# Ring depth, pipeline lead distances and loop unroll of the raw-Bass relational GNN pipeline, with row normalisation placed on ScalarE alone

A Trainium2 kernel in raw Bass, reviewed for correctness before it was run.

## The reference

~~~python
import numpy as np
import jax
import jax.numpy as jnp
def _softmax(x, axis=-1):
    return jax.nn.softmax(x, axis=axis)
def _gelu(x):
    return jax.nn.gelu(x, approximate=True)
def _silu(x):
    return jax.nn.silu(x)
def _sigmoid(x):
    return jax.nn.sigmoid(x)
def _layernorm(x, axis=-1, eps=1e-05):
    m = jnp.mean(x, axis=axis, keepdims=True)
    v = jnp.var(x, axis=axis, keepdims=True)
    return (x - m) / jnp.sqrt(v + eps)
def _scatter_add(tgt, idx, src, axis=0):
    return tgt.at[idx].add(src)
def _segment_sum(src, seg, n):
    return jax.ops.segment_sum(src, seg, n)
kernel_name = 'mk_adj_preln_d1_adj_r2_c89a44'
def setup_inputs(seed: int=0):
    np.random.seed(seed)
    _w = jnp.asarray
    def _rec_inputs():
        import jax
        import jax.numpy as jnp
        _gk = jax.random.key(seed)
        x = -0.001547 + 1.001 * jax.random.normal(jax.random.fold_in(_gk, 1), (128, 128, 128), jnp.float32)
        _a = jax.random.bernoulli(jax.random.fold_in(_gk, 2), 0.125, (128, 128, 128))
        _a = jnp.logical_or(_a, jnp.eye(128, dtype=bool))
        adj = _a.astype(jnp.int32)
        _nm = jnp.ones((128, 128), dtype=bool)
        nodemask = jnp.where(_nm, 1.0, 0.0).astype(jnp.float32)
        return (x, adj, nodemask)
    x, adj, nodemask = _rec_inputs()
    def _L0_gnn_setup():
        import jax, jax.numpy as jnp
        import numpy as np
        D_MODEL = 128
        NUM_REL = 40
        def _direction(x, W, Wg, b, bg, adj, rel_ids):
            h = x @ W.T
            g = h @ Wg.T
            vals = (h[:, :, None, :] + b) * jax.nn.sigmoid(g[:, :, None, :] + bg)
            onehot = (adj[..., None] == rel_ids).astype(h.dtype)
            return jnp.einsum('bnmr,bmrd->bnd', onehot, vals)
        key = jax.random.key(seed)
        ks = jax.random.split(key, 16)
        B, N, d = (2, 256, D_MODEL)
        s = 0.02
        inp = {'node': jax.random.normal(ks[0], (B, N, d), dtype=jnp.float32), 'node_mask': jnp.ones((B, N), dtype=jnp.float32), 'adj_mat': jax.random.randint(ks[1], (B, N, N), 0, 41, dtype=jnp.int32), 'W_fwd': jax.random.normal(ks[2], (d, d), dtype=jnp.float32) * s, 'W_bwd': jax.random.normal(ks[3], (d, d), dtype=jnp.float32) * s, 'W_loop': jax.random.normal(ks[4], (d, d), dtype=jnp.float32) * s, 'Wg_fwd': jax.random.normal(ks[5], (d, d), dtype=jnp.float32) * s, 'Wg_bwd': jax.random.normal(ks[6], (d, d), dtype=jnp.float32) * s, 'Wg_loop': jax.random.normal(ks[7], (d, d), dtype=jnp.float32) * s, 'b_fwd': jax.random.normal(ks[8], (NUM_REL - 1, d), dtype=jnp.float32) * s, 'b_bwd': jax.random.normal(ks[9], (NUM_REL - 1, d), dtype=jnp.float32) * s, 'b_loop': jax.random.normal(ks[10], (1, d), dtype=jnp.float32) * s, 'bg_fwd': jax.random.normal(ks[11], (NUM_REL - 1, d), dtype=jnp.float32) * s, 'bg_bwd': jax.random.normal(ks[12], (NUM_REL - 1, d), dtype=jnp.float32) * s, 'bg_loop': jax.random.normal(ks[13], (1, d), dtype=jnp.float32) * s}
        return inp
    _L0_gnn_all = _L0_gnn_setup()
    _L0_gnn_in = {k: v for k, v in _L0_gnn_all.items() if k in ('W_fwd', 'W_bwd', 'W_loop', 'Wg_fwd', 'Wg_bwd', 'Wg_loop', 'b_fwd', 'b_bwd', 'b_loop', 'bg_fwd', 'bg_bwd', 'bg_loop')}
    del _L0_gnn_all
    return {'x': x, 'adj': adj, 'nodemask': nodemask, 'L0_gnn_W_fwd': _L0_gnn_in['W_fwd'], 'L0_gnn_W_bwd': _L0_gnn_in['W_bwd'], 'L0_gnn_W_loop': _L0_gnn_in['W_loop'], 'L0_gnn_Wg_fwd': _L0_gnn_in['Wg_fwd'], 'L0_gnn_Wg_bwd': _L0_gnn_in['Wg_bwd'], 'L0_gnn_Wg_loop': _L0_gnn_in['Wg_loop'], 'L0_gnn_b_fwd': _L0_gnn_in['b_fwd'], 'L0_gnn_b_bwd': _L0_gnn_in['b_bwd'], 'L0_gnn_b_loop': _L0_gnn_in['b_loop'], 'L0_gnn_bg_fwd': _L0_gnn_in['bg_fwd'], 'L0_gnn_bg_bwd': _L0_gnn_in['bg_bwd'], 'L0_gnn_bg_loop': _L0_gnn_in['bg_loop']}
def reference(x, adj, nodemask, L0_gnn_W_fwd, L0_gnn_W_bwd, L0_gnn_W_loop, L0_gnn_Wg_fwd, L0_gnn_Wg_bwd, L0_gnn_Wg_loop, L0_gnn_b_fwd, L0_gnn_b_bwd, L0_gnn_b_loop, L0_gnn_bg_fwd, L0_gnn_bg_bwd, L0_gnn_bg_loop):
    import jax
    import jax.numpy as jnp
    def _L0_gnn_ref(node, node_mask, adj_mat, W_fwd, W_bwd, W_loop, Wg_fwd, Wg_bwd, Wg_loop, b_fwd, b_bwd, b_loop, bg_fwd, bg_bwd, bg_loop):
        import jax, jax.numpy as jnp
        import numpy as np
        D_MODEL = 128
        NUM_REL = 40
        def _direction(x, W, Wg, b, bg, adj, rel_ids):
            h = x @ W.T
            g = h @ Wg.T
            vals = (h[:, :, None, :] + b) * jax.nn.sigmoid(g[:, :, None, :] + bg)
            onehot = (adj[..., None] == rel_ids).astype(h.dtype)
            return jnp.einsum('bnmr,bmrd->bnd', onehot, vals)
        rels = jnp.arange(2, NUM_REL + 1, dtype=adj_mat.dtype)
        rel1 = jnp.array([1], dtype=adj_mat.dtype)
        adj_t = jnp.swapaxes(adj_mat, -1, -2)
        out = _direction(node, W_fwd, Wg_fwd, b_fwd, bg_fwd, adj_mat, rels)
        out = out + _direction(node, W_bwd, Wg_bwd, b_bwd, bg_bwd, adj_t, rels)
        out = out + _direction(node, W_loop, Wg_loop, b_loop, bg_loop, adj_t, rel1)
        return jax.nn.relu(out)
    h = jnp.maximum(_layernorm(x, axis=-1), 0.0)
    x = x + _L0_gnn_ref(h, nodemask, adj, L0_gnn_W_fwd, L0_gnn_W_bwd, L0_gnn_W_loop, L0_gnn_Wg_fwd, L0_gnn_Wg_bwd, L0_gnn_Wg_loop, L0_gnn_b_fwd, L0_gnn_b_bwd, L0_gnn_b_loop, L0_gnn_bg_fwd, L0_gnn_bg_bwd, L0_gnn_bg_loop)
    return x
_drawn_inputs = setup_inputs
def setup_inputs(seed=0):
    import zlib
    import numpy as np
    out = dict(_drawn_inputs(seed))
    spreads = {}
    factors = {'L0_gnn_Wg_loop': 8.0, 'L0_gnn_bg_loop': 8.0}
    for name, (base, spread) in spreads.items():
        noise = np.random.default_rng([zlib.crc32(name.encode()), seed]).standard_normal(out[name].shape)
        drawn = base * np.exp(spread * noise) if base else spread * noise
        out[name] = jnp.asarray(drawn.astype(out[name].dtype))
    for name, factor in factors.items():
        out[name] = (out[name] * factor).astype(out[name].dtype)
    return out
~~~

## The kernel before

This version passed the check below.

~~~python
from contextlib import ExitStack
import numpy as np
import concourse.bass as bass
from concourse import mybir
FP32, FP32R, BF16, INT32 = mybir.dt.float32, mybir.dt.float32r, mybir.dt.bfloat16, mybir.dt.int32
ALU = mybir.AluOpType
ACT = mybir.ActivationFunctionType
AX = mybir.AxisListType
EPS = 1e-5
GROUP = 4
CHUNK = 2
SLOTS = 4
UNROLL = 4
REL_BLOCK = 3
def build(nc, x, adj, W_fwd, W_bwd, W_loop, Wg_fwd, Wg_bwd, Wg_loop,
          b_fwd, b_bwd, b_loop, bg_fwd, bg_bwd, bg_loop, out):
    B, N, D = x.shape
    NREL = b_fwd.shape[0]
    assert N == 128 and D == 128 and B % (GROUP * CHUNK) == 0 and NREL % REL_BLOCK == 0
    GROUPS = B // GROUP
    CHUNKS = GROUPS // CHUNK
    GC = GROUP * D
    CG = GROUP * CHUNK
    CC = CG * D
    STATS, COEF, NORM, HT, PROD = 8, 6, 4, 2, 1
    LOOP_FROM = SLOTS
    LOOP_TO = LOOP_FROM + (GROUPS - STATS - LOOP_FROM) // UNROLL * UNROLL
    assert LOOP_TO > LOOP_FROM
    LOAD_AHEAD = 6
    ctx = ExitStack()
    with ctx:
        def sb(name, shape, dt=FP32):
            return ctx.enter_context(nc.sbuf_tensor(name, shape, dt))
        def sem(name):
            return ctx.enter_context(nc.semaphore(name))
        SIDE = max(B * D, 2 * NREL * D + 36 * D)
        x_all = sb("x_all", [128, SIDE])
        adj_all = sb("adj_all", [128, SIDE], INT32)
        xn = sb("xn", [128, SLOTS, GC])
        hT_hi = sb("hT_hi", [128, SLOTS, GC], FP32R)
        hT_lo = sb("hT_lo", [128, SLOTS, GC], FP32R)
        gate = sb("gate", [128, SLOTS, GC])
        vals = sb("vals", [128, SLOTS, GC])
        mask = sb("mask", [128, SLOTS, GROUP * N])
        stats = sb("stats", [128, 2, CG, 6])
        sum_neg = sb("sum_neg", [128, CG])
        diff = sb("diff", [128, CG])
        diff_sq = sb("diff_sq", [128, CG])
        squares = sb("squares", [128, CG])
        var4 = sb("var4", [128, CG])
        mean_neg = sb("mean_neg", [128, 2, CG])
        var_eps = sb("var_eps", [128, 2, CG])
        rstd = sb("rstd", [128, 2, CG])
        shift = sb("shift", [128, 2, CG])
        minus_half = sb("minus_half", [128, CG])
        minus_half_1 = minus_half[:, 0:1]
        ident = sb("ident", [128, 128])
        ones = sb("ones", [128, 1])
        w_raw = sb("w_raw", [128, 2, 128])
        w_gT = sb("w_gT", [128, 128])
        w_hi = sb("w_hi", [128, 2 * D], FP32R)
        w_lo = sb("w_lo", [128, 2 * D], FP32R)
        w_loop = sb("w_loop", [128, 2, D])
        ones_b = sb("ones_b", [128, 128], BF16)
        bias_rows = sb("bias_rows", [128, 2, 2 * D], BF16)
        bias_in = sb("bias_in", [3, 2, D])
        part = [sb(f"part{n}", [3, 2 * D], BF16) for n in range(3)]
        rest = [sb(f"rest{n}", [3, 2 * D]) for n in range(2)]
        mix = [sb(f"mix{n}", [3, 2 * D]) for n in range(2)]
        junk = sb("junk", [128, 2, CC], BF16)
        dist = sb("dist", [128, CHUNKS])
        dist_sum = sb("dist_sum", [1, 1])
        flag = sb("flag", [1, 1], INT32)
        psum = ctx.enter_context(nc.psum_tensor("psum", [128, 8 * 512], FP32))
        bank = [psum[:, n * 512:n * 512 + 512] for n in range(8)]
        hT_ps, agg_ps = bank[0:2], bank[6:8]
        prod_ps = [psum[:, n * 1024:n * 1024 + 1024].rearrange("p (g a d) -> p g a d", g=GROUP, a=2)
                   for n in (1, 2)]
        x_loaded = [sem(f"x_loaded{n}") for n in range(2)]
        adj_loaded = [sem(f"adj_loaded{n}") for n in range(2)]
        w_loaded = sem("w_loaded")
        bias_loaded = sem("bias_loaded")
        const_ready = sem("const_ready")
        half_ready = sem("half_ready")
        w_turned = sem("w_turned")
        w_copied = sem("w_copied")
        bias_step = sem("bias_step")
        stat_step = sem("stat_step")
        var_step = sem("var_step")
        stats_ready = sem("stats_ready")
        rstd_ready = sem("rstd_ready")
        coef_ready = sem("coef_ready")
        normed = sem("normed")
        normed_dve = sem("normed_dve")
        turned = sem("turned")
        hi_ready = sem("hi_ready")
        hT_ready = sem("hT_ready")
        prod_ready = sem("prod_ready")
        w_split = sem("w_split")
        gate_ready = sem("gate_ready")
        vals_ready = sem("vals_ready")
        mask_ready = sem("mask_ready")
        summed = sem("summed")
        out_ready = sem("out_ready")
        stored = sem("stored")
        dist_ready = sem("dist_ready")
        dist_total = sem("dist_total")
        flag_step = sem("flag_step")
        flag_ready = sem("flag_ready")
        adj_f32 = adj_all[:, :].bitcast(FP32)
        TABLE = NREL * D
        room = {"x": 0, "a": 0}
        def view(side, cols):
            base = x_all[:, :] if side == "x" else adj_f32
            at = room[side]
            room[side] += cols
            assert room[side] <= SIDE
            return base[:, at:at + cols]
        DIRS = (("fwd", W_fwd, Wg_fwd), ("bwd", W_bwd, Wg_bwd))
        b_tab = [view("x", TABLE) for _ in DIRS]
        bg_tab = [view("a", TABLE) for _ in DIRS]
        RB = REL_BLOCK * D
        g_x, g_xn, g_hT, g_adjf, g_adjT, g_out = (view("x", D) for _ in range(6))
        g_vals = [view("x", RB) for _ in range(2)] + [view("x", D)]
        g_P = view("x", 3 * D)
        b_loop_tab = view("x", D)
        g_W = view("x", 3 * D)
        g_gatein = [view("a", RB) for _ in range(2)] + [view("a", D)]
        g_gate = [view("a", RB) for _ in range(2)] + [view("a", D)]
        g_mask = [view("a", RB) for _ in range(2)] + [view("a", D)]
        g_G = view("a", 3 * D)
        bg_loop_tab = view("a", D)
        g_C = view("a", 3 * D)
        g_wraw = view("a", 4 * D)
        g_wgT = view("a", 2 * D)
        g_adj = sb("g_adj", [128, N], INT32)
        g_stats = sb("g_stats", [128, 6])
        g_moments = sb("g_moments", [128, 2])
        g_var = sb("g_var", [128, 1])
        g_rstd = sb("g_rstd", [128, 1])
        rel_int = sb("rel_int", [128, NREL], INT32)
        rel_id = sb("rel_id", [128, NREL])
        BLOCKS = NREL // REL_BLOCK
        UNITS = 2 * BLOCKS
        tab_loaded = sem("tab_loaded")
        rel_made = sem("rel_made")
        g_setup = sem("g_setup")
        g_w_turned = sem("g_w_turned")
        g_loaded = sem("g_loaded")
        g_stat_step = sem("g_stat_step")
        g_rstd_ready = sem("g_rstd_ready")
        g_normed = sem("g_normed")
        g_turned = sem("g_turned")
        g_hT_ready = sem("g_hT_ready")
        g_prod = sem("g_prod")
        g_PG = sem("g_PG")
        g_in_ready = sem("g_in_ready")
        g_gate_ready = sem("g_gate_ready")
        g_val_step = sem("g_val_step")
        g_vals_ready = sem("g_vals_ready")
        g_summed = sem("g_summed")
        l_in_ready = sem("l_in_ready")
        l_gate_ready = sem("l_gate_ready")
        l_val_step = sem("l_val_step")
        l_vals_ready = sem("l_vals_ready")
        g_out_ready = sem("g_out_ready")
        g_stored = sem("g_stored")
        def per_graph(ap):
            return ap.rearrange("p (g d) -> p g d", g=GROUP)
        def live(g):
            return not isinstance(g, int) or 0 <= g < GROUPS
        def late(g, slots=2):
            return not isinstance(g, int) or g >= slots
        def steps(eng, step, first, last):
            for t in range(first, LOOP_FROM):
                step(t, t // CHUNK, t % UNROLL)
            with eng.Fori(LOOP_FROM // CHUNK, (LOOP_TO - UNROLL) // CHUNK + 1, UNROLL // CHUNK) as c:
                for j in range(UNROLL):
                    step(c * CHUNK + j, c + j // CHUNK, (LOOP_FROM + j) % UNROLL)
            for t in range(LOOP_TO, last):
                step(t, t // CHUNK, t % UNROLL)
        def chunk_after(c, phase, ahead):
            return c + (phase % CHUNK + ahead) // CHUNK
        def arrived(eng, loaded, c, phase):
            p = phase // CHUNK % 2
            eng.wait_ge(loaded[p], (c - p) * 8 + 16)
        block = ctx.enter_context(nc.Block())
        @block.sync
        def _(sp):
            def places(c):
                if isinstance(c, int):
                    return c * CG, c * CC
                return sp.snap(c * CG), sp.snap(c * CC)
            def load(c, p):
                at, col = places(c)
                if not isinstance(c, int) or c >= 2:
                    sp.wait_ge(x_loaded[p], (c - p) * 8)
                    sp.wait_ge(adj_loaded[p], (c - p) * 8)
                sp.dma_start(x_all[:, bass.ds(col, CC)].rearrange("p (b d) -> p b d", b=CG),
                             x[bass.ds(at, CG), :, :].rearrange("b n d -> n b d")).then_inc(x_loaded[p], 16)
                sp.dma_start(adj_all[:, bass.ds(col, CC)].rearrange("p (b n) -> p b n", b=CG),
                             adj[bass.ds(at, CG), :, :].rearrange("b n m -> n b m")
                             ).then_inc(adj_loaded[p], 16)
            def store(c):
                at, col = places(c)
                sp.wait_ge(out_ready, c * CHUNK + CHUNK)
                sp.dma_start(out[bass.ds(at, CG), :, :].rearrange("b n d -> n b d"),
                             x_all[:, bass.ds(col, CC)].rearrange("p (b d) -> p b d", b=CG)
                             ).then_inc(stored, 16)
            ahead = min(LOAD_AHEAD, CHUNKS)
            for c in range(ahead):
                load(c, c % 2)
            even = (CHUNKS - ahead) // 2 * 2
            if even:
                with sp.Fori(ahead, ahead + even - 1, 2) as c:
                    for j in range(2):
                        load(c + j, (ahead + j) % 2)
                        store(c + j - ahead)
            for c in range(even, CHUNKS):
                store(c)
            sp.wait_ge(stored, 16 * CHUNKS)
            sp.wait_ge(flag_ready, 1)
            with sp.If(sp.value_load(flag[0:1, 0:1], min_val=0, max_val=1) != 0):
                for d, (b_, bg_) in enumerate(((b_fwd, bg_fwd), (b_bwd, bg_bwd))):
                    sp.dma_start(b_tab[d], b_.rearrange("(o r) d -> o (r d)", o=1).to_broadcast([128, TABLE])
                                 ).then_inc(tab_loaded, 16)
                    sp.dma_start(bg_tab[d], bg_.rearrange("(o r) d -> o (r d)", o=1).to_broadcast([128, TABLE])
                                 ).then_inc(tab_loaded, 16)
                sp.dma_start(b_loop_tab, b_loop.to_broadcast([128, D])).then_inc(tab_loaded, 16)
                sp.dma_start(bg_loop_tab, bg_loop.to_broadcast([128, D])).then_inc(tab_loaded, 16)
                for d, (_, W, Wg) in enumerate(DIRS):
                    sp.dma_start(g_wraw[:, 2 * d * D:2 * d * D + D], W).then_inc(tab_loaded, 16)
                    sp.dma_start(g_wraw[:, 2 * d * D + D:2 * d * D + 2 * D], Wg).then_inc(tab_loaded, 16)
                sp.sem_inc(g_stored, 16)
                with sp.Fori(0, B) as b:
                    sp.wait_ge(g_stored, b * 16 + 16)
                    sp.dma_start(g_x, x[bass.ds(b, 1), :, :].rearrange("o n d -> n (o d)")
                                 ).then_inc(g_loaded, 16)
                    sp.dma_start(g_adj[:, :], adj[bass.ds(b, 1), :, :].rearrange("o n m -> n (o m)")
                                 ).then_inc(g_loaded, 16)
                    sp.wait_ge(g_out_ready, b + 2)
                    sp.dma_start(out[bass.ds(b, 1), :, :].rearrange("o n d -> n (o d)"), g_out
                                 ).then_inc(g_stored, 16)
                sp.wait_ge(g_stored, 16 * B + 16)
        @block.gpsimd
        def _(pool):
            pool.memset(minus_half[:, :], -0.5).then_inc(half_ready, 1)
            pool.memset(ident[:, :], 0.0).then_inc(const_ready, 1)
            pool.wait_ge(const_ready, 1)
            pool.affine_select(out=ident[:, :], in_=ident[:, :], compare_op=ALU.not_equal, fill=1.0,
                               base=0, pattern=[[-1, 128]], channel_multiplier=1).then_inc(const_ready, 1)
            pool.memset(ones_b[:, :], 1.0).then_inc(const_ready, 1)
            pool.memset(ones[:, :], 1.0).then_inc(const_ready, 1)
            pool.wait_ge(half_ready, 1)
            def coefficients(c, p):
                pool.wait_ge(stats_ready, c + 1)
                if not isinstance(c, int) or c >= 2:
                    pool.wait_ge(normed, c * CHUNK - CHUNK)
                    pool.wait_ge(normed_dve, c - 1)
                pool.tensor_tensor(rstd[:, p, :], var_eps[:, p, :], minus_half[:, :], ALU.pow
                                   ).then_inc(rstd_ready, 1)
                pool.wait_ge(rstd_ready, c + 1)
                pool.tensor_tensor(shift[:, p, :], mean_neg[:, p, :], rstd[:, p, :], ALU.mult
                                   ).then_inc(coef_ready, 1)
            def edges(g, c, phase):
                s = phase % SLOTS
                if phase % CHUNK == 0:
                    arrived(pool, adj_loaded, c, phase)
                if late(g, SLOTS):
                    pool.wait_ge(summed, g - SLOTS + 1)
                pool.tensor_copy(mask[:, s, :], adj_all[:, bass.ds(g * GC, GC)]).then_inc(mask_ready, 1)
            def step(t, c, phase):
                if phase % CHUNK == 0 and live(t + COEF):
                    coefficients(chunk_after(c, phase, COEF), (phase + COEF) // CHUNK % 2)
                if live(t + 1):
                    edges(t + 1, chunk_after(c, phase, 1), (phase + 1) % UNROLL)
            steps(pool, step, -COEF, GROUPS)
            pool.wait_ge(flag_ready, 1)
            with pool.If(pool.value_load(flag[0:1, 0:1], min_val=0, max_val=1) != 0):
                pool.iota(rel_int[:, :], pattern=[[1, NREL]], base=2, channel_multiplier=0
                          ).then_inc(rel_made, 1)
                with pool.Fori(0, B) as b:
                    pool.wait_ge(g_stat_step, b * 3 + 3)
                    pool.tensor_tensor(g_rstd[:, :], g_var[:, :], minus_half[:, 0:1], ALU.pow
                                       ).then_inc(g_rstd_ready, 1)
        @block.scalar
        def _(act):
            act.preload_act_table(ACT.Sigmoid)
            act.dma_start(w_raw[:, 0, :], W_loop).then_inc(w_loaded, 16)
            act.dma_start(w_raw[:, 1, :], Wg_loop).then_inc(w_loaded, 16)
            act.dma_start(bias_in[:, 0, :], b_loop.to_broadcast([3, D])).then_inc(bias_loaded, 16)
            act.dma_start(bias_in[:, 1, :], bg_loop.to_broadcast([3, D])).then_inc(bias_loaded, 16)
            def normalise(g, c, phase):
                s, p = phase % SLOTS, phase // CHUNK % 2
                if phase % CHUNK == 0:
                    act.wait_ge(coef_ready, c + 1)
                if late(g, SLOTS):
                    act.wait_ge(turned, g - SLOTS + 1)
                for j in range(GROUP - (phase % CHUNK == CHUNK - 1)):
                    k = phase % CHUNK * GROUP + j
                    last = nc.scalar.activation(
                        xn[:, s, j * D:j * D + D], x_all[:, bass.ds(g * GC + j * D, D)], ACT.Identity,
                        bias=shift[:, p, k:k + 1], scale=rstd[:, p, k:k + 1])
                last.then_inc(normed, 1)
            def relu_turned(g, phase):
                act.wait_ge(turned, g + 1)
                if late(g, SLOTS):
                    act.wait_ge(prod_ready, g - SLOTS + 1)
                nc.scalar.activation(hT_hi[:, phase % SLOTS, :], hT_ps[phase % 2], ACT.Relu).then_inc(hi_ready, 1)
            def sigmoid(g, phase):
                act.wait_ge(prod_ready, g + 1)
                if late(g, SLOTS):
                    act.wait_ge(vals_ready, g - SLOTS + 1)
                nc.scalar.activation(per_graph(gate[:, phase % SLOTS, :]), prod_ps[phase % 2][:, :, 1, :], ACT.Sigmoid
                                     ).then_inc(gate_ready, 1)
            def watch(c, phase):
                arrived(act, adj_loaded, c, phase)
                nc.scalar.activation(junk[:, phase // CHUNK % 2, :], adj_all[:, bass.ds(c * CC, CC)], ACT.Abs,
                                     bias=minus_half_1,
                                     accum_out=dist[:, bass.ds(c, 1)]).then_inc(dist_ready, 1)
            def step(t, c, phase):
                if live(t):
                    sigmoid(t, phase)
                if live(t + NORM):
                    normalise(t + NORM, chunk_after(c, phase, NORM), (phase + NORM) % UNROLL)
                if live(t + HT):
                    relu_turned(t + HT, (phase + HT) % UNROLL)
                if phase % CHUNK == 0 and live(t):
                    watch(c, phase)
            act.wait_ge(half_ready, 1)
            steps(act, step, -NORM, GROUPS)
            act.wait_ge(flag_ready, 1)
            with act.If(act.value_load(flag[0:1, 0:1], min_val=0, max_val=1) != 0):
                with act.Fori(0, B) as b:
                    act.wait_ge(g_turned, b + 1)
                    nc.scalar.activation(g_hT, bank[0][:, 0:D], ACT.Relu)
                    nc.scalar.activation(g_adjT, bank[1][:, 0:N], ACT.Copy).then_inc(g_hT_ready, 1)
                    act.wait_ge(g_prod, b + 1)
                    nc.scalar.activation(g_P, bank[2][:, 0:3 * D], ACT.Copy)
                    nc.scalar.activation(g_G, bank[3][:, 0:3 * D], ACT.Copy).then_inc(g_PG, 1)
                    act.wait_ge(l_in_ready, b + 1)
                    nc.scalar.activation(g_gate[2], g_gatein[2], ACT.Sigmoid).then_inc(l_gate_ready, 1)
                    with act.Fori(0, BLOCKS) as k:
                        for d in range(2):
                            act.wait_ge(g_in_ready, b * UNITS + k * 2 + (d + 1))
                            nc.scalar.activation(g_gate[d], g_gatein[d], ACT.Sigmoid
                                                 ).then_inc(g_gate_ready, 1)
        @block.vector
        def _(dve):
            nc.vector.memset(bias_rows[:, :, :], 0.0).then_inc(bias_step, 1)
            def row_stats(g, c, phase):
                p = phase // CHUNK % 2
                if phase % CHUNK == 0:
                    arrived(dve, x_loaded, c, phase)
                for j in range(GROUP):
                    k = phase % CHUNK * GROUP + j
                    last = nc.vector.bn_stats(stats[:, p, k, :], x_all[:, bass.ds(g * GC + j * D, D)])
                if phase % CHUNK == CHUNK - 1:
                    last.then_inc(stat_step, 1)
                    st = stats[:, p, :, :]
                    dve.wait_ge(stat_step, c * 3 + 1)
                    nc.vector.scalar_tensor_tensor(out=sum_neg[:, :], in0=st[:, :, 1], scalar=-1.0,
                                                   in1=st[:, :, 4], op0=ALU.mult, op1=ALU.subtract)
                    nc.vector.tensor_tensor(squares[:, :], st[:, :, 2], st[:, :, 5], ALU.add)
                    nc.vector.tensor_tensor(diff[:, :], st[:, :, 1], st[:, :, 4], ALU.subtract
                                            ).then_inc(stat_step, 1)
                    dve.wait_ge(stat_step, c * 3 + 2)
                    nc.vector.tensor_tensor(diff_sq[:, :], diff[:, :], diff[:, :], ALU.mult
                                            ).then_inc(stat_step, 1)
                    if late(g, 2 * CHUNK):
                        dve.wait_ge(coef_ready, c - 1)
                    nc.vector.tensor_scalar(mean_neg[:, p, :], sum_neg[:, :], 0.5, None, ALU.mult)
                    dve.wait_ge(stat_step, c * 3 + 3)
                    nc.vector.scalar_tensor_tensor(out=var4[:, :], in0=squares[:, :], scalar=4.0 / D,
                                                   in1=diff_sq[:, :], op0=ALU.mult, op1=ALU.add
                                                   ).then_inc(var_step, 1)
                    dve.wait_ge(var_step, c + 1)
                    nc.vector.tensor_scalar(var_eps[:, p, :], var4[:, :], 0.25, EPS, ALU.mult, ALU.add
                                            ).then_inc(stats_ready, 1)
            def messages(g, phase):
                s = phase % SLOTS
                dve.wait_ge(gate_ready, g + 1)
                if late(g, SLOTS):
                    dve.wait_ge(summed, g - SLOTS + 1)
                nc.vector.tensor_tensor(per_graph(vals[:, s, :]), prod_ps[phase % 2][:, :, 0, :],
                                        per_graph(gate[:, s, :]), ALU.mult).then_inc(vals_ready, 1)
            def low_part(g, phase):
                s = phase % SLOTS
                dve.wait_ge(hi_ready, g + 1)
                if late(g, SLOTS):
                    dve.wait_ge(prod_ready, g - SLOTS + 1)
                nc.vector.scalar_tensor_tensor(out=hT_lo[:, s, :], in0=hT_ps[phase % 2], scalar=0.0,
                                               in1=hT_hi[:, s, :].bitcast(FP32), op0=ALU.max,
                                               op1=ALU.subtract).then_inc(hT_ready, 1)
            def normalise(g, c, phase):
                s, p, j = phase % SLOTS, phase // CHUNK % 2, GROUP - 1
                dve.wait_ge(coef_ready, c + 1)
                if late(g, SLOTS):
                    dve.wait_ge(turned, g - SLOTS + 1)
                nc.vector.tensor_scalar(
                    xn[:, s, j * D:j * D + D], x_all[:, bass.ds(g * GC + j * D, D)],
                    rstd[:, p, CG - 1:CG], shift[:, p, CG - 1:CG], ALU.mult, ALU.add
                ).then_inc(normed_dve, 1)
            def output(g, phase):
                s = phase % 2
                dve.wait_ge(summed, g + 1)
                cols = x_all[:, bass.ds(g * GC, GC)]
                nc.vector.scalar_tensor_tensor(out=cols, in0=agg_ps[s], scalar=0.0, in1=cols,
                                               op0=ALU.max, op1=ALU.add).then_inc(out_ready, 1)
            def prepare():
                dve.wait_ge(w_turned, 1)
                nc.vector.tensor_copy(w_loop[:, 0, :], bank[6][:, 0:128])
                nc.vector.tensor_copy(w_gT[:, :], bank[6][:, 128:256]).then_inc(w_copied, 1)
                dve.wait_ge(w_turned, 2)
                nc.vector.tensor_copy(w_loop[:, 1, :], bank[7][:, 0:128]).then_inc(w_copied, 1)
                dve.wait_ge(w_copied, 2)
                w_both = w_loop[:, :, :].rearrange("p a d -> p (a d)")
                nc.vector.tensor_copy(w_hi[:, :], w_both).then_inc(w_copied, 1)
                dve.wait_ge(w_copied, 3)
                nc.vector.tensor_tensor(w_lo[:, :], w_both, w_hi[:, :].bitcast(FP32), ALU.subtract
                                        ).then_inc(w_split, 1)
                dve.wait_ge(bias_loaded, 32)
                b_row = bias_in[:, :, :].rearrange("p a d -> p (a d)")
                nc.vector.tensor_copy(part[0][:, :], b_row).then_inc(bias_step, 1)
                dve.wait_ge(bias_step, 2)
                nc.vector.tensor_tensor(rest[0][:, :], b_row, part[0][:, :], ALU.subtract).then_inc(bias_step, 1)
                dve.wait_ge(bias_step, 3)
                nc.vector.tensor_copy(part[1][:, :], rest[0][:, :]).then_inc(bias_step, 1)
                dve.wait_ge(bias_step, 4)
                nc.vector.tensor_tensor(rest[1][:, :], rest[0][:, :], part[1][:, :], ALU.subtract
                                        ).then_inc(bias_step, 1)
                dve.wait_ge(bias_step, 5)
                nc.vector.tensor_copy(part[2][:, :], rest[1][:, :]).then_inc(bias_step, 1)
                dve.wait_ge(const_ready, 4)
                nc.vector.tensor_scalar(mix[0][:, :], part[0][:, :], ident[0:3, 0:1], None, ALU.mult
                                        ).then_inc(bias_step, 1)
                dve.wait_ge(bias_step, 7)
                nc.vector.scalar_tensor_tensor(out=mix[1][:, :], in0=part[1][:, :], scalar=ident[0:3, 1:2],
                                               in1=mix[0][:, :], op0=ALU.mult, op1=ALU.add).then_inc(bias_step, 1)
                dve.wait_ge(bias_step, 8)
                nc.vector.scalar_tensor_tensor(out=mix[0][:, :], in0=part[2][:, :], scalar=ident[0:3, 2:3],
                                               in1=mix[1][:, :], op0=ALU.mult, op1=ALU.add).then_inc(bias_step, 1)
                dve.wait_ge(bias_step, 9)
                for j in range(2):
                    nc.vector.tensor_copy(bias_rows[0:3, j, :], mix[0][:, :]).then_inc(bias_step, 1)
            def step(t, c, phase):
                if isinstance(t, int) and t == -STATS + CHUNK:
                    prepare()
                if live(t):
                    messages(t, phase)
                if live(t - 1):
                    output(t - 1, (phase - 1) % UNROLL)
                if live(t + HT):
                    low_part(t + HT, (phase + HT) % UNROLL)
                if phase % CHUNK == CHUNK - 1 and live(t + NORM):
                    normalise(t + NORM, chunk_after(c, phase, NORM), (phase + NORM) % UNROLL)
                if live(t + STATS):
                    row_stats(t + STATS, chunk_after(c, phase, STATS), (phase + STATS) % UNROLL)
            steps(dve, step, -STATS, GROUPS + 1)
            dve.wait_ge(dist_total, 1)
            nc.vector.reduce_sum(dist_sum[:, :], bank[0][0:1, 0:CHUNKS], axis=AX.X).then_inc(flag_step, 1)
            dve.wait_ge(flag_step, 1)
            nc.vector.tensor_scalar(flag[:, :], dist_sum[:, :], 0.5 * B * N * N, None, ALU.is_gt).then_inc(flag_ready, 1)
            dve.wait_ge(flag_ready, 1)
            with dve.If(dve.value_load(flag[0:1, 0:1], min_val=0, max_val=1) != 0):
                dve.wait_ge(stored, 16 * CHUNKS)
                dve.wait_ge(rel_made, 1)
                nc.vector.tensor_copy(rel_id[:, :], rel_int[:, :]).then_inc(g_summed, 1)
                nc.vector.tensor_copy(g_W[:, 2 * D:3 * D], w_loop[:, 0, :]).then_inc(g_summed, 1)
                nc.vector.tensor_copy(g_C[:, 2 * D:3 * D], w_loop[:, 1, :]).then_inc(g_out_ready, 1)
                for d in range(2):
                    dve.wait_ge(g_w_turned, 2 * d + 1)
                    nc.vector.tensor_copy(g_W[:, d * D:d * D + D], bank[6][:, 0:128])
                    nc.vector.tensor_copy(g_wgT[:, d * D:d * D + D], bank[6][:, 128:256]
                                          ).then_inc(g_setup, 1)
                    dve.wait_ge(g_w_turned, 2 * d + 2)
                    nc.vector.tensor_copy(g_C[:, d * D:d * D + D], bank[7][:, 0:128]).then_inc(g_setup, 1)
                dve.wait_ge(tab_loaded, 16 * 10)
                def wide(ap, n):
                    return ap.unsqueeze(1).to_broadcast([128, n, D])
                def blocks(ap, n):
                    return ap.rearrange("p (r d) -> p r d", r=n)
                with dve.Fori(0, B) as b:
                    dve.wait_ge(g_loaded, b * 32 + 32)
                    nc.vector.bn_stats(g_stats[:, :], g_x).then_inc(g_stat_step, 1)
                    dve.wait_ge(g_stat_step, b * 3 + 1)
                    nc.vector.tensor_copy(g_adjf, g_adj[:, :])
                    nc.vector.bn_aggr(g_moments[:, :], g_stats[:, :]).then_inc(g_stat_step, 1)
                    dve.wait_ge(g_stat_step, b * 3 + 2)
                    nc.vector.tensor_scalar(g_var[:, :], g_moments[:, 1:2], EPS, None, ALU.add
                                            ).then_inc(g_stat_step, 1)
                    dve.wait_ge(g_rstd_ready, b + 1)
                    nc.vector.tensor_scalar(g_xn, g_x, g_moments[:, 0:1], g_rstd[:, 0:1],
                                            ALU.subtract, ALU.mult).then_inc(g_normed, 1)
                    dve.wait_ge(g_PG, b + 1)
                    nc.vector.tensor_tensor(g_gatein[2], g_G[:, 2 * D:3 * D], bg_loop_tab, ALU.add
                                            ).then_inc(l_in_ready, 1)
                    nc.vector.tensor_scalar(g_mask[2], g_adjf, 1.0, None, ALU.is_equal)
                    nc.vector.tensor_tensor(g_vals[2], g_P[:, 2 * D:3 * D], b_loop_tab, ALU.add
                                            ).then_inc(l_val_step, 1)
                    dve.wait_ge(l_val_step, b + 1)
                    dve.wait_ge(l_gate_ready, b + 1)
                    nc.vector.tensor_tensor(g_vals[2], g_vals[2], g_gate[2], ALU.mult
                                            ).then_inc(l_vals_ready, 1)
                    with dve.Fori(0, BLOCKS) as k:
                        for d in range(2):
                            nc.vector.tensor_tensor(
                                blocks(g_gatein[d], REL_BLOCK), wide(g_G[:, d * D:d * D + D], REL_BLOCK),
                                blocks(bg_tab[d][:, bass.ds(k * RB, RB)], REL_BLOCK), ALU.add
                            ).then_inc(g_in_ready, 1)
                        for d in range(2):
                            dve.wait_ge(g_summed, b * UNITS + k * 2 + (d + 1))
                            nc.vector.tensor_tensor(
                                blocks(g_mask[d], REL_BLOCK), wide((g_adjT, g_adjf)[d], REL_BLOCK),
                                rel_id[:, bass.ds(k * REL_BLOCK, REL_BLOCK)].unsqueeze(2)
                                .to_broadcast([128, REL_BLOCK, N]), ALU.is_equal)
                            nc.vector.tensor_tensor(
                                blocks(g_vals[d], REL_BLOCK), wide(g_P[:, d * D:d * D + D], REL_BLOCK),
                                blocks(b_tab[d][:, bass.ds(k * RB, RB)], REL_BLOCK), ALU.add
                            ).then_inc(g_val_step, 1)
                            dve.wait_ge(g_val_step, b * UNITS + k * 2 + (d + 1))
                            dve.wait_ge(g_gate_ready, b * UNITS + k * 2 + (d + 1))
                            nc.vector.tensor_tensor(g_vals[d], g_vals[d], g_gate[d], ALU.mult
                                                    ).then_inc(g_vals_ready, 1)
                    dve.wait_ge(g_summed, b * UNITS + (UNITS + 2))
                    nc.vector.scalar_tensor_tensor(out=g_out, in0=bank[4][:, 0:D], scalar=0.0, in1=g_x,
                                                   op0=ALU.max, op1=ALU.add).then_inc(g_out_ready, 1)
        @block.tensor
        def _(pe):
            def turn_weights(raw_w, raw_g, gT, ready, copied, at):
                nc.tensor.transpose(bank[6][:, 0:128], raw_w, ident[:, :])
                nc.tensor.transpose(bank[6][:, 128:256], raw_g, ident[:, :]).then_inc(ready, 1)
                pe.wait_ge(copied, at)
                nc.tensor.matmul(bank[7][:, 0:128], raw_w, gT, start=True, stop=True).then_inc(ready, 1)
            pe.wait_ge(const_ready, 4)
            pe.wait_ge(w_loaded, 32)
            turn_weights(w_raw[:, 0, :], w_raw[:, 1, :], w_gT[:, :], w_turned, w_copied, 1)
            def turn_rows(g, c, phase):
                s = phase % 2
                pe.wait_ge(normed, g + 1)
                if phase % CHUNK == CHUNK - 1:
                    pe.wait_ge(normed_dve, c + 1)
                if late(g):
                    pe.wait_ge(hT_ready, g - 1)
                for j in range(GROUP):
                    last = nc.tensor.transpose(hT_ps[s][:, j * N:j * N + N], xn[:, phase % SLOTS, j * D:j * D + D],
                                               ident[:, :])
                last.then_inc(turned, 1)
            def products(g, phase):
                s = phase % 2
                pe.wait_ge(hT_ready, g + 1)
                if late(g):
                    pe.wait_ge(vals_ready, g - 1)
                for q in range(0, GROUP, 2):
                    nc.tensor.matmul(prod_ps[s][:, q:q + 2, :, :], ones_b[:, :], bias_rows[:, :, :],
                                     start=True, stop=False)
                    for j in (q, q + 1):
                        hi, lo = (h[:, phase % SLOTS, j * N:j * N + N] for h in (hT_hi, hT_lo))
                        to = prod_ps[s][:, j, :, :]
                        nc.tensor.matmul(to, hi, w_hi[:, :], start=False, stop=False)
                        nc.tensor.matmul(to, hi, w_lo[:, :], start=False, stop=False)
                        last = nc.tensor.matmul(to, lo, w_hi[:, :], start=False, stop=(j == q + 1))
                last.then_inc(prod_ready, 1)
            def aggregate(g, phase):
                s = phase % 2
                pe.wait_ge(mask_ready, g + 1)
                pe.wait_ge(vals_ready, g + 1)
                if late(g):
                    pe.wait_ge(out_ready, g - 1)
                for j in range(GROUP):
                    last = nc.tensor.matmul(agg_ps[s][:, j * D:j * D + D],
                                            mask[:, phase % SLOTS, j * N:j * N + N],
                                            vals[:, phase % SLOTS, j * D:j * D + D], start=True, stop=True)
                last.then_inc(summed, 1)
            def step(t, c, phase):
                if live(t + HT):
                    turn_rows(t + HT, chunk_after(c, phase, HT), (phase + HT) % UNROLL)
                if live(t + PROD):
                    if isinstance(t, int) and t == -PROD:
                        pe.wait_ge(w_split, 1)
                        pe.wait_ge(bias_step, 11)
                    products(t + PROD, (phase + PROD) % UNROLL)
                if live(t):
                    aggregate(t, phase)
            steps(pe, step, -HT, GROUPS)
            pe.wait_ge(dist_ready, CHUNKS)
            pe.wait_ge(hT_ready, GROUPS)
            nc.tensor.matmul(bank[0][0:1, 0:CHUNKS], ones[:, :], dist[:, :], start=True, stop=True
                             ).then_inc(dist_total, 1)
            pe.wait_ge(flag_ready, 1)
            with pe.If(pe.value_load(flag[0:1, 0:1], min_val=0, max_val=1) != 0):
                pe.wait_ge(tab_loaded, 16 * 10)
                for d in range(2):
                    if d:
                        pe.wait_ge(g_setup, 2)
                    turn_weights(g_wraw[:, 2 * d * D:2 * d * D + D],
                                 g_wraw[:, 2 * d * D + D:2 * d * D + 2 * D],
                                 g_wgT[:, d * D:d * D + D], g_w_turned, g_setup, 2 * d + 1)
                pe.wait_ge(g_setup, 4)
                with pe.Fori(0, B) as b:
                    pe.wait_ge(g_normed, b + 1)
                    nc.tensor.transpose(bank[0][:, 0:N], g_xn, ident[:, :])
                    nc.tensor.transpose(bank[1][:, 0:N], g_adjf, ident[:, :]).then_inc(g_turned, 1)
                    pe.wait_ge(g_hT_ready, b + 1)
                    nc.tensor.matmul(bank[2][:, 0:3 * D], g_hT, g_W, start=True, stop=True)
                    nc.tensor.matmul(bank[3][:, 0:3 * D], g_hT, g_C, start=True, stop=True
                                     ).then_inc(g_prod, 1)
                    pe.wait_ge(l_vals_ready, b + 1)
                    pe.wait_ge(g_out_ready, b + 1)
                    nc.tensor.matmul(bank[4][:, 0:D], g_mask[2], g_vals[2], start=True, stop=False,
                                     skip_group_check=True)
                    with pe.Fori(0, BLOCKS) as k:
                        for d in range(2):
                            pe.wait_ge(g_vals_ready, b * UNITS + k * 2 + (d + 1))
                            for r in range(REL_BLOCK):
                                last = nc.tensor.matmul(bank[4][:, 0:D], g_mask[d][:, r * N:r * N + N],
                                                        g_vals[d][:, r * D:r * D + D], start=False,
                                                        stop=False, skip_group_check=True)
                            last.then_inc(g_summed, 1)
_INS = ["x", "adj", "L0_gnn_W_fwd", "L0_gnn_W_bwd", "L0_gnn_W_loop", "L0_gnn_Wg_fwd", "L0_gnn_Wg_bwd",
        "L0_gnn_Wg_loop", "L0_gnn_b_fwd", "L0_gnn_b_bwd", "L0_gnn_b_loop", "L0_gnn_bg_fwd",
        "L0_gnn_bg_bwd", "L0_gnn_bg_loop"]
def kernel(**inputs):
    import concourse.bacc as bacc
    from concourse.bass_utils import run_bass_kernel_spmd
    nc = bacc.Bacc("TRN2", target_bir_lowering=False, num_devices=1)
    arrays, args = {}, []
    for name in _INS:
        a = np.ascontiguousarray(inputs[name])
        arrays[f"in_{name}"] = a
        args.append(nc.dram_tensor(f"in_{name}", a.shape, mybir.dt.from_np(a.dtype), kind="ExternalInput").ap())
    out = nc.dram_tensor("out", arrays["in_x"].shape, FP32, kind="ExternalOutput").ap()
    build(nc, *args, out)
    r = run_bass_kernel_spmd(nc, [arrays], core_ids=[0])
    return r.results[0]["out"]
~~~

## The change

The main pipeline runs with two slots per intermediate buffer instead of four, and with shorter lead distances between stages. The steady-state loop is unrolled eight steps at a time and starts at group 2. ScalarE does the whole layer-norm scaling, so the VectorE share and its `normed_dve` semaphore go away. The edge-value watch moves to odd steps and writes a single scratch buffer.

~~~diff
--- before.py
+++ after.py
@@ -8,10 +8,9 @@
 AX = mybir.AxisListType
 EPS = 1e-5
 GROUP = 4
 CHUNK = 2
-SLOTS = 4
-UNROLL = 4
+UNROLL = 8
 REL_BLOCK = 3
 def build(nc, x, adj, W_fwd, W_bwd, W_loop, Wg_fwd, Wg_bwd, Wg_loop,
           b_fwd, b_bwd, b_loop, bg_fwd, bg_bwd, bg_loop, out):
     B, N, D = x.shape
@@ -21,10 +20,10 @@
     CHUNKS = GROUPS // CHUNK
     GC = GROUP * D
     CG = GROUP * CHUNK
     CC = CG * D
-    STATS, COEF, NORM, HT, PROD = 8, 6, 4, 2, 1
-    LOOP_FROM = SLOTS
+    STATS, COEF, NORM, HT, PROD = 6, 4, 3, 2, 1
+    LOOP_FROM = 2
     LOOP_TO = LOOP_FROM + (GROUPS - STATS - LOOP_FROM) // UNROLL * UNROLL
     assert LOOP_TO > LOOP_FROM
     LOAD_AHEAD = 6
     ctx = ExitStack()
@@ -35,14 +34,14 @@
             return ctx.enter_context(nc.semaphore(name))
         SIDE = max(B * D, 2 * NREL * D + 36 * D)
         x_all = sb("x_all", [128, SIDE])
         adj_all = sb("adj_all", [128, SIDE], INT32)
-        xn = sb("xn", [128, SLOTS, GC])
-        hT_hi = sb("hT_hi", [128, SLOTS, GC], FP32R)
-        hT_lo = sb("hT_lo", [128, SLOTS, GC], FP32R)
-        gate = sb("gate", [128, SLOTS, GC])
-        vals = sb("vals", [128, SLOTS, GC])
-        mask = sb("mask", [128, SLOTS, GROUP * N])
+        xn = sb("xn", [128, 2, GC])
+        hT_hi = sb("hT_hi", [128, 2, GC], FP32R)
+        hT_lo = sb("hT_lo", [128, 2, GC], FP32R)
+        gate = sb("gate", [128, 2, GC])
+        vals = sb("vals", [128, 2, GC])
+        mask = sb("mask", [128, 2, GROUP * N])
         stats = sb("stats", [128, 2, CG, 6])
         sum_neg = sb("sum_neg", [128, CG])
         diff = sb("diff", [128, CG])
         diff_sq = sb("diff_sq", [128, CG])
@@ -66,9 +65,9 @@
         bias_in = sb("bias_in", [3, 2, D])
         part = [sb(f"part{n}", [3, 2 * D], BF16) for n in range(3)]
         rest = [sb(f"rest{n}", [3, 2 * D]) for n in range(2)]
         mix = [sb(f"mix{n}", [3, 2 * D]) for n in range(2)]
-        junk = sb("junk", [128, 2, CC], BF16)
+        junk = sb("junk", [128, CC], BF16)
         dist = sb("dist", [128, CHUNKS])
         dist_sum = sb("dist_sum", [1, 1])
         flag = sb("flag", [1, 1], INT32)
         psum = ctx.enter_context(nc.psum_tensor("psum", [128, 8 * 512], FP32))
@@ -90,9 +89,8 @@
         stats_ready = sem("stats_ready")
         rstd_ready = sem("rstd_ready")
         coef_ready = sem("coef_ready")
         normed = sem("normed")
-        normed_dve = sem("normed_dve")
         turned = sem("turned")
         hi_ready = sem("hi_ready")
         hT_ready = sem("hT_ready")
         prod_ready = sem("prod_ready")
@@ -255,20 +253,19 @@
             def coefficients(c, p):
                 pool.wait_ge(stats_ready, c + 1)
                 if not isinstance(c, int) or c >= 2:
                     pool.wait_ge(normed, c * CHUNK - CHUNK)
-                    pool.wait_ge(normed_dve, c - 1)
                 pool.tensor_tensor(rstd[:, p, :], var_eps[:, p, :], minus_half[:, :], ALU.pow
                                    ).then_inc(rstd_ready, 1)
                 pool.wait_ge(rstd_ready, c + 1)
                 pool.tensor_tensor(shift[:, p, :], mean_neg[:, p, :], rstd[:, p, :], ALU.mult
                                    ).then_inc(coef_ready, 1)
             def edges(g, c, phase):
-                s = phase % SLOTS
+                s = phase % 2
                 if phase % CHUNK == 0:
                     arrived(pool, adj_loaded, c, phase)
-                if late(g, SLOTS):
-                    pool.wait_ge(summed, g - SLOTS + 1)
+                if late(g):
+                    pool.wait_ge(summed, g - 1)
                 pool.tensor_copy(mask[:, s, :], adj_all[:, bass.ds(g * GC, GC)]).then_inc(mask_ready, 1)
             def step(t, c, phase):
                 if phase % CHUNK == 0 and live(t + COEF):
                     coefficients(chunk_after(c, phase, COEF), (phase + COEF) // CHUNK % 2)
@@ -290,44 +287,46 @@
             act.dma_start(w_raw[:, 1, :], Wg_loop).then_inc(w_loaded, 16)
             act.dma_start(bias_in[:, 0, :], b_loop.to_broadcast([3, D])).then_inc(bias_loaded, 16)
             act.dma_start(bias_in[:, 1, :], bg_loop.to_broadcast([3, D])).then_inc(bias_loaded, 16)
             def normalise(g, c, phase):
-                s, p = phase % SLOTS, phase // CHUNK % 2
+                s, p = phase % 2, phase // CHUNK % 2
                 if phase % CHUNK == 0:
                     act.wait_ge(coef_ready, c + 1)
-                if late(g, SLOTS):
-                    act.wait_ge(turned, g - SLOTS + 1)
-                for j in range(GROUP - (phase % CHUNK == CHUNK - 1)):
+                if late(g):
+                    act.wait_ge(turned, g - 1)
+                for j in range(GROUP):
                     k = phase % CHUNK * GROUP + j
                     last = nc.scalar.activation(
                         xn[:, s, j * D:j * D + D], x_all[:, bass.ds(g * GC + j * D, D)], ACT.Identity,
                         bias=shift[:, p, k:k + 1], scale=rstd[:, p, k:k + 1])
                 last.then_inc(normed, 1)
             def relu_turned(g, phase):
+                s = phase % 2
                 act.wait_ge(turned, g + 1)
-                if late(g, SLOTS):
-                    act.wait_ge(prod_ready, g - SLOTS + 1)
-                nc.scalar.activation(hT_hi[:, phase % SLOTS, :], hT_ps[phase % 2], ACT.Relu).then_inc(hi_ready, 1)
+                if late(g):
+                    act.wait_ge(prod_ready, g - 1)
+                nc.scalar.activation(hT_hi[:, s, :], hT_ps[s], ACT.Relu).then_inc(hi_ready, 1)
             def sigmoid(g, phase):
+                s = phase % 2
                 act.wait_ge(prod_ready, g + 1)
-                if late(g, SLOTS):
-                    act.wait_ge(vals_ready, g - SLOTS + 1)
-                nc.scalar.activation(per_graph(gate[:, phase % SLOTS, :]), prod_ps[phase % 2][:, :, 1, :], ACT.Sigmoid
+                if late(g):
+                    act.wait_ge(vals_ready, g - 1)
+                nc.scalar.activation(per_graph(gate[:, s, :]), prod_ps[s][:, :, 1, :], ACT.Sigmoid
                                      ).then_inc(gate_ready, 1)
             def watch(c, phase):
                 arrived(act, adj_loaded, c, phase)
-                nc.scalar.activation(junk[:, phase // CHUNK % 2, :], adj_all[:, bass.ds(c * CC, CC)], ACT.Abs,
+                nc.scalar.activation(junk[:, :], adj_all[:, bass.ds(c * CC, CC)], ACT.Abs,
                                      bias=minus_half_1,
                                      accum_out=dist[:, bass.ds(c, 1)]).then_inc(dist_ready, 1)
             def step(t, c, phase):
                 if live(t):
                     sigmoid(t, phase)
+                if live(t + HT):
+                    relu_turned(t + HT, (phase + HT) % UNROLL)
                 if live(t + NORM):
                     normalise(t + NORM, chunk_after(c, phase, NORM), (phase + NORM) % UNROLL)
-                if live(t + HT):
-                    relu_turned(t + HT, (phase + HT) % UNROLL)
-                if phase % CHUNK == 0 and live(t):
-                    watch(c, phase)
+                if phase % 2 == 1 and live(t + 1):
+                    watch(chunk_after(c, phase, 1), (phase + 1) % UNROLL)
             act.wait_ge(half_ready, 1)
             steps(act, step, -NORM, GROUPS)
             act.wait_ge(flag_ready, 1)
             with act.If(act.value_load(flag[0:1, 0:1], min_val=0, max_val=1) != 0):
@@ -377,31 +376,22 @@
                     dve.wait_ge(var_step, c + 1)
                     nc.vector.tensor_scalar(var_eps[:, p, :], var4[:, :], 0.25, EPS, ALU.mult, ALU.add
                                             ).then_inc(stats_ready, 1)
             def messages(g, phase):
-                s = phase % SLOTS
+                s = phase % 2
                 dve.wait_ge(gate_ready, g + 1)
-                if late(g, SLOTS):
-                    dve.wait_ge(summed, g - SLOTS + 1)
-                nc.vector.tensor_tensor(per_graph(vals[:, s, :]), prod_ps[phase % 2][:, :, 0, :],
+                if late(g):
+                    dve.wait_ge(summed, g - 1)
+                nc.vector.tensor_tensor(per_graph(vals[:, s, :]), prod_ps[s][:, :, 0, :],
                                         per_graph(gate[:, s, :]), ALU.mult).then_inc(vals_ready, 1)
             def low_part(g, phase):
-                s = phase % SLOTS
+                s = phase % 2
                 dve.wait_ge(hi_ready, g + 1)
-                if late(g, SLOTS):
-                    dve.wait_ge(prod_ready, g - SLOTS + 1)
-                nc.vector.scalar_tensor_tensor(out=hT_lo[:, s, :], in0=hT_ps[phase % 2], scalar=0.0,
+                if late(g):
+                    dve.wait_ge(prod_ready, g - 1)
+                nc.vector.scalar_tensor_tensor(out=hT_lo[:, s, :], in0=hT_ps[s], scalar=0.0,
                                                in1=hT_hi[:, s, :].bitcast(FP32), op0=ALU.max,
                                                op1=ALU.subtract).then_inc(hT_ready, 1)
-            def normalise(g, c, phase):
-                s, p, j = phase % SLOTS, phase // CHUNK % 2, GROUP - 1
-                dve.wait_ge(coef_ready, c + 1)
-                if late(g, SLOTS):
-                    dve.wait_ge(turned, g - SLOTS + 1)
-                nc.vector.tensor_scalar(
-                    xn[:, s, j * D:j * D + D], x_all[:, bass.ds(g * GC + j * D, D)],
-                    rstd[:, p, CG - 1:CG], shift[:, p, CG - 1:CG], ALU.mult, ALU.add
-                ).then_inc(normed_dve, 1)
             def output(g, phase):
                 s = phase % 2
                 dve.wait_ge(summed, g + 1)
                 cols = x_all[:, bass.ds(g * GC, GC)]
@@ -451,10 +441,8 @@
                 if live(t - 1):
                     output(t - 1, (phase - 1) % UNROLL)
                 if live(t + HT):
                     low_part(t + HT, (phase + HT) % UNROLL)
-                if phase % CHUNK == CHUNK - 1 and live(t + NORM):
-                    normalise(t + NORM, chunk_after(c, phase, NORM), (phase + NORM) % UNROLL)
                 if live(t + STATS):
                     row_stats(t + STATS, chunk_after(c, phase, STATS), (phase + STATS) % UNROLL)
             steps(dve, step, -STATS, GROUPS + 1)
             dve.wait_ge(dist_total, 1)
@@ -534,17 +522,15 @@
                 nc.tensor.matmul(bank[7][:, 0:128], raw_w, gT, start=True, stop=True).then_inc(ready, 1)
             pe.wait_ge(const_ready, 4)
             pe.wait_ge(w_loaded, 32)
             turn_weights(w_raw[:, 0, :], w_raw[:, 1, :], w_gT[:, :], w_turned, w_copied, 1)
-            def turn_rows(g, c, phase):
+            def turn_rows(g, phase):
                 s = phase % 2
                 pe.wait_ge(normed, g + 1)
-                if phase % CHUNK == CHUNK - 1:
-                    pe.wait_ge(normed_dve, c + 1)
                 if late(g):
                     pe.wait_ge(hT_ready, g - 1)
                 for j in range(GROUP):
-                    last = nc.tensor.transpose(hT_ps[s][:, j * N:j * N + N], xn[:, phase % SLOTS, j * D:j * D + D],
+                    last = nc.tensor.transpose(hT_ps[s][:, j * N:j * N + N], xn[:, s, j * D:j * D + D],
                                                ident[:, :])
                 last.then_inc(turned, 1)
             def products(g, phase):
                 s = phase % 2
@@ -554,9 +540,9 @@
                 for q in range(0, GROUP, 2):
                     nc.tensor.matmul(prod_ps[s][:, q:q + 2, :, :], ones_b[:, :], bias_rows[:, :, :],
                                      start=True, stop=False)
                     for j in (q, q + 1):
-                        hi, lo = (h[:, phase % SLOTS, j * N:j * N + N] for h in (hT_hi, hT_lo))
+                        hi, lo = (h[:, s, j * N:j * N + N] for h in (hT_hi, hT_lo))
                         to = prod_ps[s][:, j, :, :]
                         nc.tensor.matmul(to, hi, w_hi[:, :], start=False, stop=False)
                         nc.tensor.matmul(to, hi, w_lo[:, :], start=False, stop=False)
                         last = nc.tensor.matmul(to, lo, w_hi[:, :], start=False, stop=(j == q + 1))
@@ -567,15 +553,14 @@
                 pe.wait_ge(vals_ready, g + 1)
                 if late(g):
                     pe.wait_ge(out_ready, g - 1)
                 for j in range(GROUP):
-                    last = nc.tensor.matmul(agg_ps[s][:, j * D:j * D + D],
-                                            mask[:, phase % SLOTS, j * N:j * N + N],
-                                            vals[:, phase % SLOTS, j * D:j * D + D], start=True, stop=True)
+                    last = nc.tensor.matmul(agg_ps[s][:, j * D:j * D + D], mask[:, s, j * N:j * N + N],
+                                            vals[:, s, j * D:j * D + D], start=True, stop=True)
                 last.then_inc(summed, 1)
             def step(t, c, phase):
                 if live(t + HT):
-                    turn_rows(t + HT, chunk_after(c, phase, HT), (phase + HT) % UNROLL)
+                    turn_rows(t + HT, (phase + HT) % UNROLL)
                 if live(t + PROD):
                     if isinstance(t, int) and t == -PROD:
                         pe.wait_ge(w_split, 1)
                         pe.wait_ge(bias_step, 11)
~~~

## The check

The check is the build for the chip, then a run in the instruction-level simulator with its race detector on. The run must end, and the outputs must be finite and agree with the reference within bounds. The ways it can end:

A. it passes
B. a data race: two accesses to the same memory (SBUF, PSUM or DRAM) that nothing orders, a PSUM bank conflict among them
C. a semaphore race: a wait that different increments can meet, or an increment or clear that is not ordered with a wait and can change what the wait sees
D. deadlock or hang: instructions wait on each other for ever, whether the build finds the cycle, the simulator stops, or the run times out
E. NaN or inf turns up in an output or on the way
F. wrong values: finite, but they differ from the reference by more than the check allows
G. a read of memory that was never written or still holds another tile's data, or an access out of bounds
H. the build refuses the kernel: no space, an operand or instruction that the hardware rules do not allow, or a check of the builder such as low-precision accumulation
I. the chip stops the program with an error

## The review, before the run

**Trip counts.** With B=128, GROUPS=32 and CHUNKS=16. LOOP_TO = 2 + (32-6-2)//8*8 = 26. `Fori(1, 10, 4)` gives c = 1, 5, 9, so t = 2..25, and the tail starts at 26. `(LOOP_FROM + j) % UNROLL` equals t % 8 on every trip. `c + j // CHUNK` equals t // 2 because t is `c * CHUNK + j`. The furthest look-ahead in the loop is 25+6 = 31, so treating symbolic groups as live is right. The smallest g that reaches a symbolic `late(g)` is 2, and the smallest chunk in `coefficients` there is 3.

**Odd NORM.** For even phase `chunk_after` adds (0+3)//2 = 1, and for odd phase it adds 2. Both match (t+3)//2. At t=-3, phase is 5, which gives chunk 0 and phase 0.

**Two-slot rings.** Each writer of g must wait for the last reader of g-2.
- `xn`: ACT waits `turned, g - 1`. PE waits `normed, g + 1`, and `normed` now covers all four columns.
- `hT_ps`: `turn_rows` waits `hT_ready, g - 1`, which follows both the relu read and the `low_part` read.
- `hT_hi`, `hT_lo`: both writers wait `prod_ready, g - 1`.
- `prod_ps`: PE waits `vals_ready, g - 1`. The ACT read precedes the DVE read through `gate_ready`, so the two never share a bank at once.
- `gate`: `vals_ready, g - 1`. `vals` and `mask`: `summed, g - 1`. `agg_ps`: `out_ready, g - 1`.

**rstd and shift.** Pool waits `normed, c * CHUNK - CHUNK`, that is, groups through 2c-3. This covers chunk c-2. DVE no longer reads these tensors, so dropping the `normed_dve` wait is sound. DVE rewrites `mean_neg` and `var_eps` only after `coef_ready, c - 1`.

**junk, the least trusted place.** It is now one buffer, and no engine waits on `dist_ready` until the end, so consecutive writes need another ordering path. `watch(c)` ends step t. Step t+1 issues `normalise(t+4)`, whose `normed` lets PE run `turn_rows(t+4)`. `relu_turned(t+4)` in step t+2 waits `turned` ≥ t+5, ahead of `watch(c+1)`.

ACT completes in order, so the earlier write has finished. At the start, watch(0) at t=-1 and watch(1) at t=1 are tied by normalise(3) and relu(3). At the end, the watches at t=27 and t=29 are tied by normalise(31) and relu(31). The order of relu before normalise does not break the path.

**Watch count.** Watches run at t = -1, 1, ..., 29. That is 16 increments against `dist_ready, CHUNKS`. The 0/1 edges sum to exactly 1048576 in fp32, so the strict `is_gt` leaves the flag at 0.

**Deadlock.**
- `sigmoid(t)` needs `products(t)` from PE step t-1.
- `products(t+1)` needs `low_part(t+1)` from DVE step t-1.
- `low_part(t+2)` needs `relu(t+2)`, then `turn_rows(t+2)` in step t, then `normalise(t+2)` in ACT step t-1.
- `normalise(t+3)`, when it opens a chunk, needs Pool step t-1. That needs `row_stats` from DVE step t-2.
- No dependency points forward. `prepare()` at t=-4 needs only PE's weight turn, the constants and the bias DMAs. PE waits for `w_split` and `bias_step` 11 before its first product.
- Load c waits for outputs through group 2c-13, while its first reader, DVE at step 2c-6, has already done output 2c-7.

**Setup and tail.** Banks 6 and 7 are read by `prepare()` before `w_split`, hence before the first aggregate. Bank 0 is reused only after `hT_ready, GROUPS`. The overlaid fallback tables still load only after all stores and the flag.

**Names and space.** No `SLOTS` or `normed_dve` reference remains, and the `turn_rows` call matches its new signature. SBUF use shrinks. The larger loop body could raise register pressure, but its expressions are of the same kind.

**Numerics.** The fourth column uses the same scale and shift as the others, now through the Identity activation. Matmul dtypes and the split are untouched.

Chances: A 93%, B 2.5%, C 0.5%, D 1%, E 0.3%, F 1%, G 0.4%, H 1%, I 0.3%.
Forecast: A

## The result

The version passed the check.

## Why

The run settles that the build accepted the eight-step loop body, that the program ended, that the race detector found nothing it reports, and that the values agreed. The reasons below come from the code. Every variant named is not run.

**Two-slot rings.** Each writer of group g waits until the reader of g-2 has finished, because `late(g)` now pairs with `g - 1`. For `xn`, ACT waits `turned, g - 1` before rewriting the slot that `turn_rows(g-2)` read. The same count guards `hT_hi` and `hT_lo` (`prod_ready`), `gate` (`vals_ready`), and `vals` and `mask` (`summed`). For `mask`, an old bound of `g - 3` on two slots would have let Pool in while PE might still read g-2, which is a race.

**Row normalisation on one engine.** VectorE used to write the fourth column of every odd group. That function, its wait in `turn_rows` and its wait in `coefficients` are gone, and ACT now loops `for j in range(GROUP)`. `normed` therefore counts whole groups. Had the old shorter range stayed, that column of the odd slot would never have been written, and the transpose would have read unwritten memory.

**Scale and shift.** Pool rewrites slot c%2 after `pool.wait_ge(normed, c * CHUNK - CHUNK)`, which covers groups through 2c-3, the end of chunk c-2. ACT is now the only other engine that reads them, so one semaphore is enough.

**The single `junk` buffer.** The only wait on its writes' semaphore is PE's `dist_ready, CHUNKS` after the loop, so any ordering between them must come through other work.
- In ACT's code order, `watch` ends an odd step t, and `normalise(t+4)` follows in step t+1.
- `relu_turned(t+4)` comes in step t+2, before that step's watch, and waits `turned, g + 1`.
- `turn_rows(t+4)` raises that count only after `normed` counts the normalise issued behind the first watch.

This path depends on `NORM` minus `HT` being 1. With the old `NORM` of 4, the normalise behind `relu_turned(t+4)` would sit in step t, ahead of the watch, and this path would not order the two writes. A second path in the code does not use that distance: in PE's order `turn_rows(t+4)` follows `aggregate(t+1)`, whose wait on `vals_ready` needs `messages(t+1)` and so `sigmoid(t+1)`, which ACT issues behind the first watch. The passing version before had the `NORM` of 4 and two `junk` slots. The run does not settle whether two ScalarE writes in program order would be reported without such a path.

**Odd lead and longer loop.** LOOP_TO is 26, so the loop runs c = 1, 5, 9 and covers t = 2 to 25. t is `c * CHUNK + j`, so `c + j // CHUNK` equals t // 2. Eight steps are four chunks, so slot parity is the same on every trip. `chunk_after` adds 1 or 2 for the odd lead of 3, according to phase. An odd LOOP_FROM would have started the loop one group too early, out of step with its phases, and misnumbered chunks on alternate steps.

**Counts and progress.** Watches run at t = -1, 1, ..., 29, which gives the sixteen increments that `dist_ready, CHUNKS` needs. A test of `live(t)` in place of `live(t + 1)` would have dropped the first watch and added one past the last chunk. For progress, `normalise(2c)` in ACT step 2c-3 needs Pool step 2c-4, which needs DVE step 2c-5, so this chain does not point forward.

**What stays open.** With 0/1 edges the distance sum equals the threshold exactly and `is_gt` gives 0. By this count the fallback branch is not entered, so it is not run here. Whether the new schedule is faster is not shown. Other values of B are not run.

## On a chip

The pass leaves open whether ScalarE finishes its activations in the order assumed where one increment on the last of four stands for all four; the Trainium skill's "PSUM — Partial Sum Buffer" calls that engine's queue strict FIFO and says an attached increment fires on completion. Timing on a chip, and the accuracy of the real activation tables, rest on nothing shown.

## The review in hindsight

The forecast was right. Its least trusted step was the trace for `junk`, a scratch buffer whose successive writes no wait of their own separates: "`relu_turned(t+4)` in step t+2 waits `turned` ≥ t+5, ahead of `watch(c+1)`", checked also at both ends of the run.

Two small gaps remain. The review did not say that this path holds only because `NORM` and `HT` are one step apart; with the earlier lead of 4 the same argument fails, though the path through `aggregate(t+1)` would still hold. It also stated "ACT completes in order" without giving a ground for it.

The ring table, the watch count of sixteen and the step-by-step dependency list closed the other suspicions with lines of code.

## What to carry to other kernels

When ring depth shrinks, recompute each reuse wait (group minus depth plus one, where the semaphore rises by one per group counted from 0), and check that the awaited semaphore covers every remaining reader and writer. When work moves from one engine to another, check that the remaining loop covers the whole tile and that each removed wait had lost its reader or writer. For a scratch buffer whose successive writes no wait of their own separates, trace which later wait orders its successive writes, and redo that trace whenever a stage's lead changes.
